# # Second-phase Strassen operands: renumbering of two activation blocks, with the Vector and Scalar queues reordered around the last leaf products

A Trainium2 kernel in raw Bass, reviewed for correctness before it was run.

## The reference

~~~python
import numpy as np
import jax
import jax.numpy as jnp
def _softmax(x, axis=-1):
    return jax.nn.softmax(x, axis=axis)
def _gelu(x):
    return jax.nn.gelu(x, approximate=True)
def _silu(x):
    return jax.nn.silu(x)
def _sigmoid(x):
    return jax.nn.sigmoid(x)
def _layernorm(x, axis=-1, eps=1e-05):
    m = jnp.mean(x, axis=axis, keepdims=True)
    v = jnp.var(x, axis=axis, keepdims=True)
    return (x - m) / jnp.sqrt(v + eps)
def _scatter_add(tgt, idx, src, axis=0):
    return tgt.at[idx].add(src)
def _segment_sum(src, seg, n):
    return jax.ops.segment_sum(src, seg, n)
kernel_name = 'mk_cond_resid_d4_seqx_r4_f276be'
def setup_inputs(seed: int=0):
    np.random.seed(seed)
    _w = jnp.asarray
    def _rec_inputs():
        import jax
        import jax.numpy as jnp
        _rk = jax.random.key(seed)
        x = -7.109e-05 + 0.9999 * jax.random.normal(jax.random.fold_in(_rk, 1), (32, 64, 1024), jnp.float32)
        _lenS = 64 - jax.random.randint(jax.random.fold_in(_rk, 7), (32,), 0, max(1, 64 // 4) + 1, jnp.int32)
        _lenS2 = 64 - jax.random.randint(jax.random.fold_in(_rk, 8), (32,), 0, max(1, 64 // 4) + 1, jnp.int32)
        itok_B_0_15 = jax.random.randint(jax.random.fold_in(_rk, 11), (32,), 0, 16, jnp.int32)
        itok_B_0_2 = jax.random.randint(jax.random.fold_in(_rk, 12), (32,), 0, 3, jnp.int32)
        itok_B_3_7 = jax.random.randint(jax.random.fold_in(_rk, 13), (32,), 3, 8, jnp.int32)
        return (x, itok_B_0_15, itok_B_0_2, itok_B_3_7)
    x, itok_B_0_15, itok_B_0_2, itok_B_3_7 = _rec_inputs()
    def _L0_cond_setup():
        import jax, jax.numpy as jnp
        import numpy as np
        NUM_CONDITIONS = 16
        IN_CH = 64
        OUT_CH = 64
        B = 64
        T = 1024
        key = jax.random.key(seed)
        k_x, k_w, k_c = jax.random.split(key, 3)
        x = jax.random.normal(k_x, (B, IN_CH, T), dtype=jnp.float32)
        bound = float(np.sqrt(6.0 / IN_CH))
        weights = jax.random.uniform(k_w, (NUM_CONDITIONS, IN_CH, OUT_CH), dtype=jnp.float32, minval=-bound, maxval=bound)
        condition = jax.random.randint(k_c, (B,), 0, NUM_CONDITIONS, dtype=jnp.int64)
        return {'x': x, 'weights': weights, 'condition': condition}
    _L0_cond_all = _L0_cond_setup()
    _L0_cond_in = {k: v for k, v in _L0_cond_all.items() if k in ('weights',)}
    del _L0_cond_all
    def _L1_cond_setup():
        import jax, jax.numpy as jnp
        import numpy as np
        B, C, T = (64, 64, 1024)
        S, D = (16, 64)
        key = jax.random.key(seed)
        k1, k2, k3 = jax.random.split(key, 3)
        x = jax.random.normal(k1, (B, C, T), dtype=jnp.float32)
        condition = jax.random.randint(k2, (B,), 0, S, dtype=jnp.int64)
        bound = float(np.sqrt(6.0 / C))
        weights = jax.random.uniform(k3, (S, C, D), dtype=jnp.float32, minval=-bound, maxval=bound)
        return {'x': x, 'condition': condition, 'weights': weights}
    _L1_cond_all = _L1_cond_setup()
    _L1_cond_in = {k: v for k, v in _L1_cond_all.items() if k in ('weights',)}
    del _L1_cond_all
    def _L2_cond_setup():
        import jax, jax.numpy as jnp
        import numpy as np
        B, S, D_IN, D_OUT = (4, 512, 1024, 1024)
        R, NUM_LABELERS = (32, 5)
        LORA_SCALING = 16 / 32
        key = jax.random.key(seed)
        k1, k2, k3, k4, k5 = jax.random.split(key, 5)
        x = jax.random.normal(k1, (B, S, D_IN), dtype=jnp.float32)
        labeler_index = jax.random.randint(k2, (B,), 0, NUM_LABELERS, dtype=jnp.int64)
        W = jax.random.normal(k3, (D_OUT, D_IN), dtype=jnp.float32) * 0.02
        lora_A = jax.random.normal(k4, (NUM_LABELERS, D_IN, R), dtype=jnp.float32) * 0.02
        lora_B_w = jax.random.normal(k5, (D_OUT, R), dtype=jnp.float32) * 0.02
        return {'x': x, 'labeler_index': labeler_index, 'W': W, 'lora_A': lora_A, 'lora_B_w': lora_B_w}
    _L2_cond_all = _L2_cond_setup()
    _L2_cond_in = {k: v for k, v in _L2_cond_all.items() if k in ('W', 'lora_A', 'lora_B_w')}
    del _L2_cond_all
    def _L3_cond_setup():
        import jax, jax.numpy as jnp
        import numpy as np
        MAX_LORAS, OUT, IN = (8, 1024, 1024)
        B, S = (4, 512)
        key = jax.random.key(seed)
        k1, k2, k3 = jax.random.split(key, 3)
        x = jax.random.normal(k1, (B, S, IN), dtype=jnp.float32)
        weight = jax.random.normal(k2, (MAX_LORAS, OUT, IN), dtype=jnp.float32) * 0.02
        adapter_ids = jax.random.randint(k3, (B,), 0, MAX_LORAS, dtype=jnp.int32)
        return {'x': x, 'weight': weight, 'adapter_ids': adapter_ids}
    _L3_cond_all = _L3_cond_setup()
    _L3_cond_in = {k: v for k, v in _L3_cond_all.items() if k in ('weight',)}
    del _L3_cond_all
    return {'x': x, 'itok_B_0_15': itok_B_0_15, 'itok_B_0_2': itok_B_0_2, 'itok_B_3_7': itok_B_3_7, 'L0_cond_weights': _L0_cond_in['weights'], 'L1_cond_weights': _L1_cond_in['weights'], 'L2_cond_W': _L2_cond_in['W'], 'L2_cond_lora_A': _L2_cond_in['lora_A'], 'L2_cond_lora_B_w': _L2_cond_in['lora_B_w'], 'L3_cond_weight': _L3_cond_in['weight']}
def reference(x, itok_B_0_15, itok_B_0_2, itok_B_3_7, L0_cond_weights, L1_cond_weights, L2_cond_W, L2_cond_lora_A, L2_cond_lora_B_w, L3_cond_weight):
    import jax
    import jax.numpy as jnp
    def _L0_cond_ref(x, weights, condition):
        import jax, jax.numpy as jnp
        import numpy as np
        NUM_CONDITIONS = 16
        IN_CH = 64
        OUT_CH = 64
        B = 64
        T = 1024
        W = weights[condition]
        return jnp.einsum('bct,bcd->bdt', x, W)
    def _L1_cond_ref(x, condition, weights):
        import jax, jax.numpy as jnp
        import numpy as np
        B, C, T = (64, 64, 1024)
        S, D = (16, 64)
        W = weights[condition]
        return jnp.einsum('bct,bcd->bdt', x, W)
    def _L2_cond_ref(x, labeler_index, W, lora_A, lora_B_w):
        import jax, jax.numpy as jnp
        import numpy as np
        B, S, D_IN, D_OUT = (4, 512, 1024, 1024)
        R, NUM_LABELERS = (32, 5)
        LORA_SCALING = 16 / 32
        base = jnp.einsum('bsi,oi->bso', x, W)
        labelers_A = lora_A[labeler_index]
        low = jnp.einsum('bsi,bir->bsr', x, labelers_A)
        delta = jnp.einsum('bsr,or->bso', low, lora_B_w) * LORA_SCALING
        return base + delta
    def _L3_cond_ref(x, weight, adapter_ids):
        import jax, jax.numpy as jnp
        import numpy as np
        MAX_LORAS, OUT, IN = (8, 1024, 1024)
        B, S = (4, 512)
        w = weight[adapter_ids]
        return jnp.einsum('bsi,boi->bso', x, w)
    x = x + _L0_cond_ref(x, L0_cond_weights, itok_B_0_15)
    x = x + _L1_cond_ref(x, itok_B_0_15, L1_cond_weights)
    x = x + _L2_cond_ref(x, itok_B_0_2, L2_cond_W, L2_cond_lora_A, L2_cond_lora_B_w)
    x = x + _L3_cond_ref(x, L3_cond_weight, itok_B_3_7)
    return x
_drawn_inputs = setup_inputs
def setup_inputs(seed=0):
    import zlib
    import numpy as np
    out = dict(_drawn_inputs(seed))
    spreads = {}
    factors = {}
    for name, (base, spread) in spreads.items():
        noise = np.random.default_rng([zlib.crc32(name.encode()), seed]).standard_normal(out[name].shape)
        drawn = base * np.exp(spread * noise) if base else spread * noise
        out[name] = jnp.asarray(drawn.astype(out[name].dtype))
    for name, factor in factors.items():
        out[name] = (out[name] * factor).astype(out[name].dtype)
    return out
~~~

## The kernel before

This version passed the check below.

Parts that the change does not touch are left out, as marked.

~~~python
import contextlib
import functools
import itertools
import numpy as np
import concourse.bass as bass
from concourse import mybir
F32 = mybir.dt.float32
F32R = mybir.dt.float32r
I32 = mybir.dt.int32
ALU = mybir.AluOpType
ACT = mybir.ActivationFunctionType
AX = mybir.AxisListType
P = 128
B, T, D = 32, 64, 1024
NC_, NL, R, NA = 16, 5, 32, 8
KT = D // P
PAIRS = B // 2
CH = 4
CT = B * T // CH
CB = B // CH
CP = PAIRS // CH
OPERANDS = 6
SLOTS = B // 2 + NA // 2
SURE = B // 2
ENDS = SURE - 1
LOOK = 2
RAW = 4
SEL = 4
RING = 12
UNIT = 2 * D
HALF = KT // 2
WARM = 18
CELLS = 616
BATCH0, BATCH1, SINGLE = (0, 5), (5, 5), (10, 1)
LOAD_A, LOAD_B = (11, 1), (12, 1)
THIS = (13, 4)
PLACE_A, PLACE_B, NEXT_A = (17, 2), (19, 2), (21, 2)
NEXT_B = PLACE_A
MORE = (23, 1)
END_AT = 2
WORD = 24
N_SLOTS, N_ACTIVE, ADAPTER = 0, 1, 2
HEAD = 16
PLACES = (PLACE_A, NEXT_A, PLACE_B)
AHEAD = {PLACE_A: 0, NEXT_A: 1, PLACE_B: 2}
C_E, C_B, C_TRI, C_AHEAD, C_PUT, C_SLOT = 0, NA, NA + B, NA + 2 * B, NA + 2 * B + 3, NA + 2 * B + 6
C_SIZE = C_SLOT + 3
# ... lines 48 to 59 left out
def build(nc, xt, indices, w0t, w1, wt, lora_a, lora_b, w3t, plan_c, eye_c, out):
# ... lines 61 to 90 left out
    b_split = sb("b_split", [P, D], F32R, offset=stage_at + 4 * D)
    low = sb("low", [P, CT], F32, offset=st_at)
    a_tab = sb("a_tab", [P, NL, KT, 2, R], F32R, offset=aT_at)
    sel_at = aT_at + 4 * NL * KT * 2 * R
    a_sel = sb("a_sel", [P, SEL, KT, 2, 2, R], F32R, offset=sel_at)
    leaf_sel = sb("leaf_sel", [P, 6, 2, 2 * P], F32R, offset=sel_at)
    b_at = aT_at + 4 * (NL * KT * 2 * R + SEL * KT * 4 * R)
    b_diff = sb("b_diff", [P, CT], F32R, offset=b_at)
    low_split = sb("low_split", [P, 2, CT], F32R, offset=b_at + 4 * CT)
    assert b_at + 4 * 3 * CT <= ring_at
    tiles_of = lambda half: slice(HALF, KT) if half == 1 else slice(0, HALF)
    cols_of = lambda half: slice(D // 2, D) if half == 1 else slice(0, D // 2)
    chunk = lambda c: slice(CT * c, CT * (c + 1))
    four = lambda ap: ap.rearrange("p (k n) -> p k n", k=HALF)
    ring_f = sb("ring_f", [P, RING * UNIT], F32, offset=ring_at)
    def out_block(half, c):
        return xT[:, tiles_of(half), chunk(c)]
    w_slot = lambda w: (1, 0, 2, 1, 2, 1)[w]
    x_slot = lambda n: (3, 4, 5, 3, 4, 5, 3, 4, 5, 4, 3, 4, 5, 3)[n]
    hi_of = lambda q: four(ring[:, 2 * UNIT * q:2 * UNIT * q + UNIT])
    lo_of = lambda q: four(ring[:, 2 * UNIT * q + UNIT:2 * UNIT * (q + 1)])
    raw_of = lambda q: four(ring_f[:, 2 * UNIT * q + UNIT:2 * UNIT * (q + 1)])
    both_of = lambda q: ring[:, 2 * UNIT * q:2 * UNIT * (q + 1)].rearrange("p (t k n) -> p t k n", t=2, k=HALF)
    kw = four(raw[:, 0:2, :].rearrange("p a n -> p (a n)"))
    stg = four(raw[:, 2:4, :].rearrange("p a n -> p (a n)"))
    b_raw = raw[:, 0, :]
    b_less = raw[:, 1, 0:CT]
    leaf_b_raw = raw[:, 1, CT:CT + 2 * P]
    a_raw = raw[:, 2:4, :].rearrange("p a n -> p (a n)")[:, 0:NL * KT * R]
    w1t, w2t, keep, b11 = out_block(2, 2), out_block(2, 3), out_block(1, 3), out_block(1, 2)
    later = w2t
    kw_flat, stg_flat = (raw[:, n:n + 2, :].rearrange("p a n -> p (a n)") for n in (0, 2))
    s1_flat = ring_f[:, (2 * w_slot(4) + 1) * UNIT:(2 * w_slot(4) + 2) * UNIT]
    flat_block = lambda src, a, half: src[a:a + 1, 2 - half:3 - half].rearrange("a b p k n -> p (a b k n)")
    diagonal_of = lambda ap: ap.rearrange("p (k m n) -> p (k m) n", k=HALF, n=P)[:, 0:HALF * HALF:HALF + 1, :]
    eye4 = eye[:, 0:P].unsqueeze(1).to_broadcast([P, HALF, P])
    t4_of = lambda j: out_block(2, j)
    x10_raw = raw_of(1)
    a22 = raw_of(0)
    quarter = lambda o, i: a22[:, 2 * (i - 1):2 * i, 2 * P * (o - 1):2 * P * o]
    as_leaf_w = lambda ap: ap.rearrange("p (k n) -> p k n", k=2)
    first_unit = [as_leaf_w(ring[:, D // 2 * n:D // 2 * (n + 1)]) for n in range(4)]
    a22_r = four(ring[:, UNIT:2 * UNIT])
    quarter_r = lambda o, i: a22_r[:, 2 * (i - 1):2 * i, 2 * P * (o - 1):2 * P * o]
    LEAF_RAW = {"A11": (1, 1), "A12": (1, 2), "A21": (2, 1), "A22": (2, 2),
                "S1": (2, 2), "S2": (2, 2), "S3": (2, 1), "S4": (1, 2)}
    leaf_w_raw = lambda name: quarter(*LEAF_RAW[name])
    sel_part = lambda n: leaf_sel[:, n, :, :]
    leaf_w = {"A11": (sel_part(0), quarter_r(1, 1)), "S1": (sel_part(1), sel_part(2)), "A12": (sel_part(3), sel_part(4)),
              "S2": (sel_part(5), quarter_r(2, 2)), "S3": (first_unit[2], quarter_r(2, 1)),
              "S4": (first_unit[3], quarter_r(1, 2)), "A22": (first_unit[0], first_unit[1])}
    block4 = lambda i, j: t4_of(j - 1)[:, 2 * (i - 1):2 * i, :]
    leaf_x_raw = {"B11": block4(1, 1), "T1": block4(1, 1), "T3": block4(1, 2), "B21": block4(2, 1), "T4": block4(2, 1),
                  "B22": block4(2, 2), "T2": block4(2, 2)}
    LEAF_UNITS = {"B11": 10, "T1": 11, "B21": 6, "T3": 7, "T2": 8, "B22": 9, "T4": 2}
    x_parts = lambda u: [ring[:, UNIT * u + D * n:UNIT * u + D * (n + 1)].rearrange("p (k n) -> p k n", k=2) for n in range(2)]
    leaf_x = {name: x_parts(u) for name, u in LEAF_UNITS.items()}
    LEAF = (("L1", "A11", "B11"), ("L5", "S1", "T1"), ("L2", "A12", "B21"), ("L6", "S2", "T2"), ("L3", "S4", "B22"),
            ("L7", "S3", "T3"), ("L4", "A22", "T4"))
    nth = lambda order, name: order.index(name) + 1
    in_w_hi = functools.partial(nth, ("A22", "A12", "A11", "S1", "S3", "S2", "S4"))
    in_x_hi = functools.partial(nth, ("B11", "T1", "B21", "T3", "B22", "T2", "T4"))
    in_leaf_w = functools.partial(nth, ("lo A22", "S1", "lo S1", "S3", "S2", "lo A12", "S4", "lo A11", "lo S3", "lo S2", "lo S4"))
    in_leaf_x = functools.partial(nth, ("lo B11", "T1", "T3", "lo T1", "lo B21", "lo T3", "lo B22", "T2", "T4", "lo T2", "lo T4"))
    def unit(g, part):
        return ring[:, g * UNIT + part * D:g * UNIT + (part + 1) * D]
    ps = [nc.alloc_psum_tensor(f"ps{i}", [P, 2, 512], F32) for i in range(4)]
    ps_low = ps[2]
    l2_banks = [ps[i][:, j, :] for i in (0, 1, 3) for j in range(2)]
    NB = len(l2_banks)
    LEAF_AT = 4 * HALF
    def ps_l2(phase, j, o):
        return l2_banks[(HALF * (2 * phase + j) + o) % NB]
    ps_x, ps_y, ps_z = ([l2_banks[(LEAF_AT + 2 * n + o) % NB] for o in range(2)] for n in range(3))
# ... lines 165 to 174 left out
    END_COLS = (slice(0, 512), slice(512, 768), slice(768, D))
    def end_acc(p, part):
        return (acc(p)[:, 0, :], acc(p)[:, 1, 0:256], acc(1 - p)[:, 1, 256:512])[part]
    TAIL = (slice(768, 896), slice(896, D))
    def tail_ps(p, half):
        return (acc(p)[:, 1, 0:128], acc(1 - p)[:, 1, 0:128])[half]
    def end_ps(p, part):
        return (acc(1 - p)[:, 0, :], acc(p)[:, 0, 0:256])[part]
    events = []
    low_events = lambda c: [("low", c, n) for n in range(CP)]
    events += [("P1", 0, o) for o in range(HALF)] + [("P1", 1, 0), ("P1", 1, 1)] + low_events(0)
    events += [("C11", 0, o) for o in range(HALF)] + [("P1", 1, 2), ("P1", 1, 3)] + low_events(1)
    events += [("C11", 1, o) for o in range(HALF)]
    for j in range(2):
        events += [(name, j, o) for name in ("P6", "P7") for o in range(HALF)]
    events += [(name, 0, o) for name, _, _ in LEAF for o in range(2)]
    for j in range(2):
        events += low_events(2 + j)
        events += [(name, j, o) for name in ("C22", "C12") for o in range(HALF)]
    at_event = {e: n + 1 for n, e in enumerate(events)}
    x_last = [("low", 0, 3), ("low", 1, 3), ("C11", 0, 3), ("C11", 1, 3), ("P6", 0, 3), ("P7", 0, 3), ("P6", 1, 3), ("P7", 1, 3),
              ("C22", 0, 1), ("low", 2, 3), ("C12", 0, 3), ("C22", 1, 1), ("low", 3, 3), ("C12", 1, 3)]
    x_before = lambda n: {8: ("L5", 0, 1), 9: ("L3", 0, 1), 10: ("L7", 0, 1), 11: x_last[9], 12: x_last[8],
                          13: x_last[10]}.get(n) or x_last[n - 3]
    w_last = [("P1", 1, 3), ("C11", 1, 3), ("P6", 1, 3), ("P7", 1, 3), ("C22", 1, 1), ("C12", 1, 3)]
    w_before = lambda w: max(v for v in range(w) if w_slot(v) == w_slot(w))
    IN_STG = ("a", "B12_0", "B11_1", "B11_0", "B11_1 again")
    in_stg = lambda name: 16 * (IN_STG.index(name) + 1)
    sem = {}
    def s(name):
        if name not in sem:
            sem[name] = nc.alloc_semaphore(name)
        return sem[name]
    def wait_l2(eng, event):
        eng.wait_ge(s("l2"), at_event[event])
    def x3_split(slot, k, start, n):
        at_slot = 2 * P * (slot % 2) + start
        return aT[:, 0, k, at_slot:at_slot + n]
    def r_tile(h):
        return aT[:, 1, 2 * h:2 * h + 2, :].rearrange("p k n -> p (k n)")
    tab = aT[:, 1, HALF:KT, :].rearrange("p k (c n) -> p (k c) n", n=P)
    def in_two(ap):
# ... lines 217 to 225 left out
    def slot_word(eng, slot):
        return eng.value_load(plan[0:1, HEAD + slot:HEAD + slot + 1], min_val=0, max_val=2 ** WORD - 1)
    def get(word, field):
        return (word >> field[0]) & (2 ** field[1] - 1)
    def batches(word):
# ... lines 231 to 248 left out
    with nc.Block() as block:
        @block.sync
        def _(sp):
            block_of = lambda src, a, half: src[a:a + 1, 2 - half:3 - half].rearrange("a b p k n -> p (a b k) n")
            x_block = lambda half, c: block_of(xt, c, half)
            w_block = lambda out_half, in_half: block_of(wt, 2 - out_half, in_half)
            def load_x(n, half, c):
                if n >= 3:
                    wait_l2(sp, x_before(n))
                sp.dma_start(raw_of(x_slot(n)), x_block(half, c)).then_inc(s(f"x_in{n}"), 16)
            def load_w(w, out_half, in_half):
                if w >= 3:
                    wait_l2(sp, w_last[w_before(w)])
                sp.dma_start(raw_of(w_slot(w)), w_block(out_half, in_half)).then_inc(s(f"w_in{w}"), 16)
            def load_stg(half, c):
                sp.dma_start(stg, x_block(half, c)).then_inc(s("stg"), 16)
            def load_kw(src):
                sp.dma_start(kw, src).then_inc(s("kw"), 16)
            def load_keep(c):
                sp.dma_start(keep, x_block(2, c)).then_inc(s("keep"), 16)
            for k in range(HALF):
                one = slice(k, k + 1)
                sp.dma_start(raw_of(w_slot(0))[:, one, :], w_block(1, 1)[:, one, :]).then_inc(s(f"w_in0_{k}"), 16)
                if k:
                    sp.dma_start(raw_of(x_slot(0))[:, one, :], x_block(1, 0)[:, one, :]).then_inc(s(f"x_in0_{k}"), 16)
                if k == 1:
                    sp.dma_start(w1_s, w1).then_inc(s("w1"), 16)
                    sp.dma_start(w0_s, w0t).then_inc(s("w0"), 16)
            load_x(1, 1, 1)
            sp.dma_start(a_raw, lora_a).then_inc(s("stg"), 16)
            load_x(2, 2, 0)
            sp.dma_start(b_raw, lora_b).then_inc(s("kw"), 16)
            load_w(1, 1, 2)
            sp.dma_start(w1t, w_block(2, 1)).then_inc(s("w1t"), 16)
            sp.dma_start(w2t, w_block(1, 1)).then_inc(s("w2t"), 16)
            def load_later(half, c):
                sp.dma_start(later, x_block(half, c)).then_inc(s("later"), 16)
            sp.wait_ge(s("b_split"), 4)
            sp.wait_ge(s("leaf_b"), 3)
            load_kw(w_block(2, 2))
            load_x(3, 2, 1)
            load_keep(2)
            sp.wait_ge(s("a_tab"), 2)
            load_stg(1, 2)
            sp.dma_start(b11, x_block(1, 0)).then_inc(s("b11"), 16)
            sp.wait_ge(s("seed"), HALF)
            sp.dma_start(t4_of(0), x_block(2, 0)).then_inc(s("B21_0"), 16)
            wait_l2(sp, ("C11", 1, 3))
            sp.dma_start(a22, w_block(2, 2)).then_inc(s("a22"), 16)
            sp.wait_ge(s("x_lo"), HALF * 6)
            load_keep(3)
            sp.wait_ge(s("w_lo"), HALF * 4)
            load_later(1, 3)
            sp.wait_ge(s("T4"), 1)
            load_stg(1, 1)
            sp.wait_ge(s("T3"), 2)
            load_later(2, 1)
            sp.wait_ge(s("T4"), 2)
            sp.wait_ge(s("x_lo"), HALF * 7)
            load_stg(1, 0)
            load_w(4, 1, 1)
            wait_l2(sp, w_last[3])
            sp.dma_start(x10_raw, x_block(2, 2)).then_inc(s("x_in10"), 16)
            load_x(9, 1, 2)
            sp.wait_ge(s("x_lo"), HALF * 9)
            load_stg(1, 1)
            sp.wait_ge(s("w_lo"), HALF * 6)
            load_kw(x_block(2, 3))
            load_x(12, 1, 3)
            def load_adapter(n, t0):
                e = sp.value_load(plan[0:1, bass.ds(n + ADAPTER, 1)], min_val=0, max_val=NA - 1)
                for t in range(t0, t0 + HALF):
                    sp.wait_ge(s("w_lo"), n * KT + (t + WBASE - RAW + 1))
                    src = w3t[bass.ds(e, 1), t * P:(t + 1) * P, :].rearrange("a p (q n) -> p (a q) n", q=2)
                    sp.dma_start(adapter_raw(t), src).then_inc(s(f"raw{t % RAW}"), 16)
            def first_adapters(k, t0):
                e = head(sp, ADAPTER + k, 0, NA - 1)
                for t in range(t0, t0 + HALF):
                    if k == 0 and t < RAW:
                        sp.wait_ge(s("x_lo"), HALF * (12 if t < 2 else 14))
                    else:
                        sp.wait_ge(s("w_lo"), KT * k + t + WBASE - RAW + 1)
                    src = w3t[bass.ds(e, 1), t * P:(t + 1) * P, :].rearrange("a p (q n) -> p (a q) n", q=2)
                    sp.dma_start(adapter_raw(t), src).then_inc(s(f"raw{t % RAW}"), 16)
            def store(p, word, name, summed=False):
                rows, single = batches(word), get(word, SINGLE)
                with sp.If(single < 1):
                    for h in range(2):
# ... lines 337 to 398 left out
        def _(pool):
# ... lines 400 to 450 left out
            w_eyes(a22, "A22")
            pool.wait_ge(s("stg"), in_stg("B11_0"))
            pool.dma_start(stg_flat, flat_block(xt, 2, 1), accum_op=ALU.add).then_inc(s("T1"), 16)
            pool.wait_ge(s("w_in4"), 16)
            pool.dma_start(s1_flat, kw_flat, accum_op=ALU.add).then_inc(s("S1_sum"), 16)
# ... lines 456 to 458 left out
            pool.tensor_tensor(v, v, eye4, ALU.add).then_inc(s("S1"), 1)
            pool.wait_ge(s("stg"), in_stg("B11_1 again"))
            pool.dma_start(stg_flat, flat_block(xt, 3, 1), accum_op=ALU.add).then_inc(s("T1"), 16)
            pool.wait_ge(s("low_lo"), 2 * CH)
            pool.wait_ge(s("low_hi"), 5 * CH)
# ... lines 464 to 496 left out
        def _(act):
            act.dma_start(raw_of(x_slot(0))[:, 0, :], xt[0, 1, :, 0, :]).then_inc(s("x_in0_0"), 16)
            act.dma_start(eye[:, :], eye_c).then_inc(s("eye"), 16)
            act.dma_start(toks[:, :, :], indices).then_inc(s("toks"), 16)
# ... lines 501 to 505 left out
            def x_hi(n, src, ks=slice(0, HALF)):
                act.activation(hi_of(x_slot(n))[:, ks, :], src[:, ks, :], ACT.Copy).then_inc(s("x_hi"), ks.stop - ks.start)
            halves = (slice(0, 2), slice(2, HALF))
            def w_loaded(w):
                act.wait_ge(s(f"w_in{w}"), 16)
                for ks in halves:
                    w_hi(w, raw_of(w_slot(w)), ks)
            def x_loaded(n):
                act.wait_ge(s(f"x_in{n}"), 16)
                for ks in halves:
                    x_hi(n, raw_of(x_slot(n)), ks)
            def x_from(n, src, name, value):
                act.wait_ge(s(name), value)
                if src is not None:
                    wait_l2(act, x_before(n))
                for ks in halves:
                    x_hi(n, raw_of(x_slot(n)) if src is None else src, ks)
            def select(pair, leaf=None):
                if leaf:
                    wait_l2(act, leaf)
                elif pair >= SEL:
                    wait_l2(act, ("low", (pair - SEL) // CP, (pair - SEL) % CP))
                for h in range(2):
                    b = 2 * pair + h
# ... lines 530 to 536 left out
            def low_cols(c):
                wait_l2(act, ("low", c, CP - 1))
                act.activation(low[:, :].rearrange("p (j n) -> p j n", n=P), low_parts_of(1), ACT.Copy).then_inc(s("low_cols"), 1)
            def low_highs(c):
                j = c % 2
                act.wait_ge(s("low_sum"), c + 1)
                if c >= 2:
                    wait_l2(act, ("L4" if j == 0 else "L3", 0, 1))
                for h, src, dst, n in ((0, 0, 0, 2), (1, 2, 2, 1), (1, 2, 0, 2), (0, 0, 3, 1), (1, 2, 3, 1)):
                    act.activation(of_batch(low_split[R * dst:R * (dst + n), j, :], h),
                                   of_batch(low[R * src:R * (src + n), :], h), ACT.Copy).then_inc(s("low_hi"), 1)
            def copy_out(event, phase, j, dst, name, os=range(HALF)):
                for o in os:
                    wait_l2(act, (event, j, o))
                    act.activation(dst[:, o, :], ps_l2(phase, j, o), ACT.Copy).then_inc(s(name), 1)
            t1 = lambda j, os=range(HALF): copy_out("P1", 0, j, out_block(2, j), "t1", os)
            c11 = lambda j, os=range(HALF): copy_out("C11", 0, j, out_block(1, j), "c11", os)
            u2 = lambda j, os=range(HALF): copy_out("P6", 1, j, out_block(1, j + 2), "u2", os)
            u3 = lambda j, os=range(HALF): copy_out("P7", 1, j, out_block(2, j + 2), "u3", os)
            def seed(j, os):
                for o in os:
                    act.wait_ge(s("t1"), HALF * j + o + 1)
                    act.wait_ge(*bank_free(nth_bank(1, j, o)))
                    act.activation(ps_l2(1, j, o), out_block(2, j)[:, o, :], ACT.Copy).then_inc(s("seed"), 1)
            def leaf_w_hi(name):
                act.activation(leaf_w[name][0], leaf_w_raw(name), ACT.Copy).then_inc(s("leaf_w_hi"), 1)
# ... lines 563 to 588 left out
            act.wait_ge(s("w_in0_0"), 16)
            act.activation(hi_of(w_slot(0))[:, 0, P:], raw_of(w_slot(0))[:, 0, P:], ACT.Copy).then_inc(s("w_hi_off"), 1)
            act.wait_ge(s("A11"), 1)
            act.activation(hi_of(w_slot(0))[:, 0, 0:P], raw_of(w_slot(0))[:, 0, 0:P], ACT.Copy).then_inc(s("w_hi"), 1)
            for k in range(1, HALF):
                one = slice(k, k + 1)
# ... lines 595 to 599 left out
            x_loaded(1)
            act.wait_ge(s("stg"), in_stg("a"))
            act.activation(a_tab[:, :, :, 0, :].rearrange("p l k r -> p (l k) r"),
                           a_raw.rearrange("p (a r) -> p a r", r=R), ACT.Copy).then_inc(s("a_tab"), 1)
            x_loaded(2)
            act.wait_ge(s("mm"), 2)
            for e in range(2):
                rows = slice(T * e, T * (e + 1))
                act.activation(mix_tab_of(rows, e), by_parity(ps_low[rows, :, :])[:, :, :, e, :], ACT.Copy).then_inc(s("mix_tab"), 1)
            act.wait_ge(s("kw"), 16)
            act.activation(b_split[:, :], b_raw, ACT.Copy, scale=0.5).then_inc(s("b_split"), 1)
            w_loaded(1)
# ... lines 612 to 638 left out
            act.wait_ge(s("A22"), HALF)
            wait_l2(act, ("low", 1, 3))
            for name in ("A22", "A12", "A11"):
                leaf_w_hi(name)
# ... lines 643 to 653 left out
            seed(1, last_two)
            x_from(7, keep, "T3", 2)
            u3(0, (3,))
            leaf_x_hi("B11", x_last[5])
            act.wait_ge(s("x_lo"), HALF * 8)
            u2(1, first_two)
            leaf_x_hi("T1", x_last[5], "T1")
            u2(1, last_two)
            leaf_x_hi("B21", x_last[6])
            leaf_x_hi("T3", x_last[6], "T3")
            act.wait_ge(s("T4"), 2)
            u3(1)
            leaf_x_hi("B22", x_last[7])
            leaf_seed()
            leaf_x_hi("T2", x_last[7], "T2")
            act.wait_ge(s("leaf_x"), in_leaf_x("lo T2"))
            leaf_out("L5", ps_z, out_block(2, 1)[:, 2:4, :], "R22")
            leaf_x_hi("T4", w_last[3], "T4")
            x_from(8, stg, "T1", 16)
            leaf_out("L6", ps_y, out_block(2, 1)[:, 0:2, :], "U2")
            w_from(4, None, "S1", 1)
            for pair in range(8, 12):
                select(pair, ("L6", 0, 1))
            x_from(10, x10_raw, "x_in10", 16)
            x_loaded(9)
            wait_l2(act, ("L4", 0, 1))
            w_from(5, kw, "S4", 16)
            low_out(2)
            for pair in range(12, 16):
                select(pair)
            x_from(11, stg, "T1", 32)
            x_loaded(12)
            x_from(13, kw, "kw", 48)
            low_out(3)
            def adapter_hi(t, dst, count8):
                act.wait_ge(s("a_eye"), count8 + (t + 1))
                act.activation(dst, adapter_raw(t), ACT.Copy).then_inc(s("w_hi"), 1)
            wait_l2(act, ("C22", 1, 1))
            for t in range(HALF):
                adapter_hi(t, in_two(unit(KT + t, 0)), 0)
            def slot_hi(i, word, tiles=(0, KT)):
                which = batches(word)
                ks = slice(*tiles)
                if i:
                    act.wait_ge(s("steps"), BEFORE3 + KT * (i - 1))
                for h in range(2):
                    act.activation(x3_split(i, ks, h * T, T), xT[:, ks, bass.ds(which[h] * T, T)], ACT.Copy).then_inc(s("s_hi"), 1)
            def rows_hi(p):
                for h in range(2):
# ... lines 703 to 705 left out
            def mixed_cols(p, word):
                single = get(word, SINGLE)
                with act.If(single < 1):
                    for h in range(2):
# ... lines 710 to 797 left out
        def _(dve):
            as_f32 = lambda ap: ap.bitcast(F32)
            dve.wait_ge(s("x_in0_0"), 16)
            dve.tensor_copy(hi_of(x_slot(0))[:, 0, :], raw_of(x_slot(0))[:, 0, :]).then_inc(s("x_hi"), 1)
            dve.wait_ge(s("eye"), 16)
            def plus_eye(n):
# ... lines 804 to 824 left out
            halves = (slice(0, 2), slice(2, HALF))
            def w_los(w, src):
                for ks in halves:
                    w_lo(w, src, ks)
            def x_los(n, src=None):
                for ks in halves:
                    x_lo(n, src, ks)
            def t3(j):
                dve.wait_ge(s("keep"), 16 * (j + 1))
                if j == 0:
                    dve.wait_ge(s("stg"), in_stg("B12_0"))
                else:
                    dve.wait_ge(s("later"), 16)
                dve.tensor_tensor(keep, keep, later if j else stg, ALU.add).then_inc(s("T3"), 1)
            def t2(j):
                dve.wait_ge(s("T3"), j + 1)
                if j == 0:
                    dve.wait_ge(s("b11"), 16)
                else:
                    dve.wait_ge(s("stg"), in_stg("B11_1"))
                dve.tensor_tensor(stg, stg if j else b11, keep, ALU.add).then_inc(s("T2"), 1)
            def t4(j):
                if j == 0:
# ... lines 848 to 851 left out
                dve.wait_ge(s("T2"), j + 1)
                dve.tensor_tensor(t4_of(j), later if j else t4_of(0), stg, ALU.add).then_inc(s("T4"), 1)
            def leaf_w_sum(name, a, b, op):
                dve.tensor_tensor(leaf_w_raw(name), a, b, op).then_inc(s("leaf_w"), 1)
# ... lines 856 to 891 left out
            def s2():
                dve.wait_ge(s("w1t"), 16)
                dve.wait_ge(s("w2t"), 16)
                dve.wait_ge(s("kw"), 32)
                dve.tensor_tensor(kw, w1t, kw, ALU.subtract).then_inc(s("S2"), 1)
                dve.wait_ge(s("S2"), 1)
                dve.tensor_tensor(kw, kw, w2t, ALU.subtract).then_inc(s("S2"), 1)
            def s3():
                dve.wait_ge(s("S2"), 2)
                dve.tensor_tensor(w2t, w2t, w1t, ALU.subtract).then_inc(s("S3"), 1)
            def add_out(event, phase, j, src, dst, name, os=range(HALF)):
                for o in os:
                    wait_l2(dve, (event, j, o))
                    dve.tensor_tensor(dst[:, o, :], ps_l2(phase, j, o), src[:, o, :], ALU.subtract).then_inc(s(name), 1)
            c22 = lambda j: add_out("C22", 2, j, out_block(2, j + 2), out_block(2, j + 2), "c22")
            c12 = lambda j: add_out("C12", 2, j, out_block(1, j + 2), out_block(1, j + 2), "c12")
# ... lines 908 to 920 left out
            def plan_steps():
# ... lines 922 to 1061 left out
                yield
            def take(n=None):
                for _ in itertools.islice(making, n):
                    pass
# ... lines 1066 to 1095 left out
            w_los(1, raw_of(w_slot(1)))
            dve.wait_ge(s("kw"), 16)
            dve.tensor_tensor(b_less, b_raw[:, cols_of(1)], b_raw[:, cols_of(2)], ALU.subtract).then_inc(s("b_less"), 1)
            dve.tensor_tensor(leaf_b_raw, b_raw[:, 0:2 * P], b_raw[:, 2 * P:4 * P], ALU.subtract).then_inc(s("leaf_b"), 1)
# ... lines 1100 to 1133 left out
            leaf_w_rest()
            x_los(7, keep)
            t4(1)
            leaf_x_lo("B11")
            leaf_x_sum("T1", block4(1, 2), block4(1, 1), ALU.subtract, "lo B11")
            leaf_x_sum("T3", block4(2, 2), block4(1, 2), ALU.subtract, "T1")
            leaf_x_lo("T1")
            mix_twice()
            take(3)
            leaf_x_lo("B21")
            leaf_x_lo("T3")
            take(3)
            leaf_x_lo("B22")
            leaf_x_sum("T2", block4(2, 2), block4(1, 1), ALU.subtract, "lo B22")
            leaf_x_sum("T4", block4(2, 1), block4(2, 2), ALU.subtract, "T2")
            leaf_x_lo("T2")
            v11, v21, v12, v22 = (out_block(2, 2 + j)[:, 2 * q:2 * q + 2, :] for j in range(2) for q in range(2))
            r11, r21, r12, r22 = (out_block(2, j)[:, 2 * q:2 * q + 2, :] for j in range(2) for q in range(2))
            leaf_add(None, tiles2(r22), v22, r22, "V22", ("R22", 1))
            leaf_x_lo("T4")
            leaf_add("L2", ps_x, v11, r11, "R11", ("u3", 1))
            x_los(8, stg)
            w_los(4, raw_of(w_slot(4)))
            leaf_add("L7", ps_y, r22, r22, "U3", ("V22", 1))
            leaf_add(None, tiles2(r12), v12, r12, "V12", ("U2", 1))
            x_los(10, x10_raw)
            leaf_add("L4", ps_y, v21, r21, "R21")
            x_los(9)
            leaf_add("L3", ps_z, r12, r12, "R12", ("V12", 1))
            take()
            w_los(5, kw)
            low_parts(2)
            c22(0)
            x_los(11, stg)
            x_los(12)
            c12(0)
            x_los(13, kw)
            low_parts(3)
            c22(1)
            def adapter_lo(tiles, n, unit_of):
                for t in range(*tiles):
                    dve.wait_ge(s("w_hi"), n * KT + (WBASE + t + 1))
                    dve.tensor_tensor(in_two(unit_of(t, 1)), adapter_raw(t), as_f32(in_two(unit_of(t, 0))), ALU.subtract)\
                       .then_inc(s("w_lo"), 1)
            adapter_lo((0, HALF), 0, lambda t, part: unit(KT + t, part))
            c12(1)
            adapter_lo((HALF, KT), 0, lambda t, part: unit(t - HALF, part))
            dve.wait_ge(s("tab_hi"), 1)
            dve.tensor_tensor(tab[:, :, T:P], mix_tab.rearrange("p (c n) -> p c n", n=T), as_f32(tab[:, :, 0:T]), ALU.subtract)\
               .then_inc(s("tab_lo"), 1)
            n_slots = head(dve, N_SLOTS, SURE, SLOTS)
            def rows_lo(p, r_hi):
                for h in range(2):
# ... lines 1187 to 1190 left out
            def mixed_sum(p, word, cols, name):
                single = get(word, SINGLE)
                with dve.If(single < 1):
                    for h in range(2):
# ... lines 1195 to 1245 left out
        def _(pe):
# ... lines 1247 to 1255 left out
            def leaf(nth, dst, start, ready=None, extra=()):
# ... lines 1257 to 1260 left out
                for o in range(2):
# ... lines 1262 to 1272 left out
                    last.then_inc(s("l2"), 1)
            def main(w, n, dst, o, start, stop, ks=range(HALF)):
                whole_wait = o == 0
                qw, qx = w_slot(w), x_slot(n)
# ... lines 1277 to 1286 left out
            def product(w, n, phase, j, start, stop, ready, os=range(HALF)):
                for o in os:
                    if start:
                        place_free(phase, j, o)
                    else:
                        pe.wait_ge(s(ready), HALF * j + o + 1)
                    main(w, n, ps_l2(phase, j, o), o, start, stop).then_inc(s("l2"), 1)
            def low_rank(c, upper, lower):
                if c:
                    pe.wait_ge(s("low_sum"), c)
# ... lines 1297 to 1317 left out
            def delta1(j, phase, o):
                return delta(b_split, D // 2 + P * o, j, ps_l2(phase, j, o)).then_inc(s("l2"), 1)
            def delta2(j, phase, o, stop=True):
                return delta(b_split, P * o, j, ps_l2(phase, j, o), stop).then_inc(s("l2"), 1)
            w, x = (hi_of(w_slot(0)), lo_of(w_slot(0))), (hi_of(x_slot(0)), lo_of(x_slot(0)))
            for k in range(HALF):
# ... lines 1324 to 1350 left out
            for j in range(2):
                low_rank(j, j, 2 + j)
                for o in range(HALF):
                    pe.wait_ge(s("t1"), HALF * j + o + 1)
                    main(1, 2 + j, ps_l2(0, j, o), o, False, False)
                    if o:
                        if o == 1:
                            low_ready(j)
                        delta1(j, 0, o - 1)
                delta1(j, 0, HALF - 1)
                if j == 0:
                    product(0, 1, 0, 1, True, True, None, (2, 3))
            for j in range(2):
                product(2, 4 + 2 * j, 1, j, False, True, "seed")
                product(3, 5 + 2 * j, 1, j, False, True, "u2")
            leaf(0, ps_x, True, lambda o: bank_free(LEAF_AT + o))
            leaf(1, ps_z, True, lambda o: bank_free(LEAF_AT + 4 + o), (b_split, 2 * P, 1))
            leaf(2, ps_x, False, lambda o: (s("leaf_seed"), o + 1), (b_split, 0, 0))
            leaf(3, ps_y, False, lambda o: (s("leaf_seed"), o + 1))
            leaf(4, ps_z, False, lambda o: (s("R22"), o + 1), (leaf_b, 0, 1))
            leaf(5, ps_y, False, lambda o: (s("U2"), o + 1))
            leaf(6, ps_y, False, lambda o: (s("U3"), o + 1), (b_split, 2 * P, 0))
            for j in range(2):
                for o in range(HALF):
                    place_free(2, j, o)
                    if o == 2:
                        low_rank(2 + j, 9 + 3 * j, 10 + 3 * j)
                    p5 = (4, 8 + 3 * j, ps_l2(2, j, o), o)
                    if o < HALF - 1:
                        main(*p5, True, False)
                main(*p5, True, False, (0, 1))
                low_ready(2 + j)
                delta2(j, 2, 0)
                main(*p5, False, False, (2, 3))
                for o in range(1, HALF):
                    delta2(j, 2, o)
                for o in range(HALF):
                    pe.wait_ge(s("c22"), HALF * j + o + 1)
                    last = main(5, 10 + 3 * j, ps_l2(2, j, o), o, False, False)
                    if j == 1:
                        last.then_inc(s("steps"), 1)
                    delta(b_diff, P * o, j, ps_l2(2, j, o)).then_inc(s("l2"), 1)
            def slot_record(i):
                return record(slot_word(pe, i))
            def record(word):
                return (pe.snap(get(word, THIS) * KT), [ring_place(pe, word, f) for f in (PLACE_A, PLACE_B)],
                        get(word, SINGLE))
            def products(i, mine, passes, tiles):
                count8, offs, _ = mine
                for k in range(*tiles):
                    if i == 0 and k == HALF:
                        pe.wait_ge(s("s_lo"), 4)
                    pe.wait_ge(s("w_lo"), count8 + (k + 1 + WBASE - KT))
                    off = offs[k // HALF] + (k % HALF) * UNIT
                    for j, (start, part) in enumerate(passes):
                        first_lo = len(passes) - 1 if start == P else 0
                        if i and k == 0 and start and j == first_lo:
# ... lines 1408 to 1414 left out
            PAIR, ALONE = ((0, 0), (0, 1), (P, 0)), ((T, 0), (T, 1))
# ... lines 1416 to 1422 left out
            def mix(p, single, st_count=None, lo_count=None):
# ... lines 1424 to 1434 left out
                with pe.Else():
                    mixed(0, mixed_ps[0], True, False)
                    mixed(1, mixed_ps[0], False, True).then_inc(s("mixed"), 1)
            def mix_last(p, part):
                pe.wait_ge(s("end_st"), 3)
# ... lines 1440 to 1540 left out
_OUT = (B, T, D)
def kernel(x, itok_B_0_15, itok_B_0_2, itok_B_3_7, L0_cond_weights, L1_cond_weights, L2_cond_W,
# ... lines 1543 to 1563 left out
    args = {n: nc.dram_tensor(n, a.shape, mybir.dt.from_np(a.dtype), kind="ExternalInput").ap() for n, a in arrays.items()}
    args["out"] = nc.dram_tensor("out", _OUT, F32, kind="ExternalOutput").ap()
# ... lines 1566 to 1568 left out
~~~

## The change

The two activation blocks of chunk 2 are renumbered so that their numbers follow the order in which they are split into high and low parts: x9 becomes the half-2 block staged in `raw_of(1)`, and x10 the half-1 block. The slot map, last-use table, loads and PE operand numbers follow the new numbering. The Vector queue splits x10 and w5 earlier and runs `low_parts(2)` before the remaining routing-plan steps, which now fill later gaps. The Scalar queue prepares x11 ahead of the last four adapter selections, because the PE needs x11 first.

~~~diff
--- before.py
+++ after.py
@@ -105,9 +105,9 @@
     ring_f = sb("ring_f", [P, RING * UNIT], F32, offset=ring_at)
     def out_block(half, c):
         return xT[:, tiles_of(half), chunk(c)]
     w_slot = lambda w: (1, 0, 2, 1, 2, 1)[w]
-    x_slot = lambda n: (3, 4, 5, 3, 4, 5, 3, 4, 5, 4, 3, 4, 5, 3)[n]
+    x_slot = lambda n: (3, 4, 5, 3, 4, 5, 3, 4, 5, 3, 4, 4, 5, 3)[n]
     hi_of = lambda q: four(ring[:, 2 * UNIT * q:2 * UNIT * q + UNIT])
     lo_of = lambda q: four(ring[:, 2 * UNIT * q + UNIT:2 * UNIT * (q + 1)])
     raw_of = lambda q: four(ring_f[:, 2 * UNIT * q + UNIT:2 * UNIT * (q + 1)])
     both_of = lambda q: ring[:, 2 * UNIT * q:2 * UNIT * (q + 1)].rearrange("p (t k n) -> p t k n", t=2, k=HALF)
@@ -124,9 +124,9 @@
     flat_block = lambda src, a, half: src[a:a + 1, 2 - half:3 - half].rearrange("a b p k n -> p (a b k n)")
     diagonal_of = lambda ap: ap.rearrange("p (k m n) -> p (k m) n", k=HALF, n=P)[:, 0:HALF * HALF:HALF + 1, :]
     eye4 = eye[:, 0:P].unsqueeze(1).to_broadcast([P, HALF, P])
     t4_of = lambda j: out_block(2, j)
-    x10_raw = raw_of(1)
+    x9_raw = raw_of(1)
     a22 = raw_of(0)
     quarter = lambda o, i: a22[:, 2 * (i - 1):2 * i, 2 * P * (o - 1):2 * P * o]
     as_leaf_w = lambda ap: ap.rearrange("p (k n) -> p k n", k=2)
     first_unit = [as_leaf_w(ring[:, D // 2 * n:D // 2 * (n + 1)]) for n in range(4)]
@@ -192,11 +192,11 @@
         events += low_events(2 + j)
         events += [(name, j, o) for name in ("C22", "C12") for o in range(HALF)]
     at_event = {e: n + 1 for n, e in enumerate(events)}
     x_last = [("low", 0, 3), ("low", 1, 3), ("C11", 0, 3), ("C11", 1, 3), ("P6", 0, 3), ("P7", 0, 3), ("P6", 1, 3), ("P7", 1, 3),
-              ("C22", 0, 1), ("low", 2, 3), ("C12", 0, 3), ("C22", 1, 1), ("low", 3, 3), ("C12", 1, 3)]
-    x_before = lambda n: {8: ("L5", 0, 1), 9: ("L3", 0, 1), 10: ("L7", 0, 1), 11: x_last[9], 12: x_last[8],
-                          13: x_last[10]}.get(n) or x_last[n - 3]
+              ("C22", 0, 1), ("C12", 0, 3), ("low", 2, 3), ("C22", 1, 1), ("low", 3, 3), ("C12", 1, 3)]
+    x_before = lambda n: {8: ("L5", 0, 1), 9: ("L7", 0, 1), 10: ("L3", 0, 1), 11: x_last[10], 12: x_last[8],
+                          13: x_last[9]}.get(n) or x_last[n - 3]
     w_last = [("P1", 1, 3), ("C11", 1, 3), ("P6", 1, 3), ("P7", 1, 3), ("C22", 1, 1), ("C12", 1, 3)]
     w_before = lambda w: max(v for v in range(w) if w_slot(v) == w_slot(w))
     IN_STG = ("a", "B12_0", "B11_1", "B11_0", "B11_1 again")
     in_stg = lambda name: 16 * (IN_STG.index(name) + 1)
@@ -307,10 +307,10 @@
             sp.wait_ge(s("x_lo"), HALF * 7)
             load_stg(1, 0)
             load_w(4, 1, 1)
             wait_l2(sp, w_last[3])
-            sp.dma_start(x10_raw, x_block(2, 2)).then_inc(s("x_in10"), 16)
-            load_x(9, 1, 2)
+            sp.dma_start(x9_raw, x_block(2, 2)).then_inc(s("x_in9"), 16)
+            load_x(10, 1, 2)
             sp.wait_ge(s("x_lo"), HALF * 9)
             load_stg(1, 1)
             sp.wait_ge(s("w_lo"), HALF * 6)
             load_kw(x_block(2, 3))
@@ -673,16 +673,16 @@
             leaf_out("L6", ps_y, out_block(2, 1)[:, 0:2, :], "U2")
             w_from(4, None, "S1", 1)
             for pair in range(8, 12):
                 select(pair, ("L6", 0, 1))
-            x_from(10, x10_raw, "x_in10", 16)
-            x_loaded(9)
+            x_from(9, x9_raw, "x_in9", 16)
+            x_loaded(10)
             wait_l2(act, ("L4", 0, 1))
             w_from(5, kw, "S4", 16)
             low_out(2)
+            x_from(11, stg, "T1", 32)
             for pair in range(12, 16):
                 select(pair)
-            x_from(11, stg, "T1", 32)
             x_loaded(12)
             x_from(13, kw, "kw", 48)
             low_out(3)
             def adapter_hi(t, dst, count8):
@@ -1155,17 +1155,18 @@
             x_los(8, stg)
             w_los(4, raw_of(w_slot(4)))
             leaf_add("L7", ps_y, r22, r22, "U3", ("V22", 1))
             leaf_add(None, tiles2(r12), v12, r12, "V12", ("U2", 1))
-            x_los(10, x10_raw)
+            x_los(9, x9_raw)
+            x_los(10)
             leaf_add("L4", ps_y, v21, r21, "R21")
-            x_los(9)
+            w_los(5, kw)
             leaf_add("L3", ps_z, r12, r12, "R12", ("V12", 1))
-            take()
-            w_los(5, kw)
             low_parts(2)
+            take(2)
             c22(0)
             x_los(11, stg)
+            take()
             x_los(12)
             c12(0)
             x_los(13, kw)
             low_parts(3)
@@ -1373,9 +1374,9 @@
             for j in range(2):
                 for o in range(HALF):
                     place_free(2, j, o)
                     if o == 2:
-                        low_rank(2 + j, 9 + 3 * j, 10 + 3 * j)
+                        low_rank(2 + j, 10 + 2 * j, 9 + 4 * j)
                     p5 = (4, 8 + 3 * j, ps_l2(2, j, o), o)
                     if o < HALF - 1:
                         main(*p5, True, False)
                 main(*p5, True, False, (0, 1))
@@ -1385,9 +1386,9 @@
                 for o in range(1, HALF):
                     delta2(j, 2, o)
                 for o in range(HALF):
                     pe.wait_ge(s("c22"), HALF * j + o + 1)
-                    last = main(5, 10 + 3 * j, ps_l2(2, j, o), o, False, False)
+                    last = main(5, 9 + 4 * j, ps_l2(2, j, o), o, False, False)
                     if j == 1:
                         last.then_inc(s("steps"), 1)
                     delta(b_diff, P * o, j, ps_l2(2, j, o)).then_inc(s("l2"), 1)
             def slot_record(i):
~~~

## The check

The check is the build for the chip, then a run in the instruction-level simulator with its race detector on. The run must end, and the outputs must be finite and agree with the reference within bounds. The ways it can end:

A. it passes
B. a data race: two accesses to the same memory (SBUF, PSUM or DRAM) that nothing orders, a PSUM bank conflict among them
C. a semaphore race: a wait that different increments can meet, or an increment or clear that is not ordered with a wait and can change what the wait sees
D. deadlock or hang: instructions wait on each other for ever, whether the build finds the cycle, the simulator stops, or the run times out
E. NaN or inf turns up in an output or on the way
F. wrong values: finite, but they differ from the reference by more than the check allows
G. a read of memory that was never written or still holds another tile's data, or an access out of bounds
H. the build refuses the kernel: no space, an operand or instruction that the hardware rules do not allow, or a check of the builder such as low-precision accumulation
I. the chip stops the program with an error

## The review, before the run

**Renaming.**
- New x9 is block (2,2), slot 3, source `raw_of(1)`. New x10 is block (1,2), slot 4.
- `low_rank(2 + j, 10 + 2 * j, 9 + 4 * j)` gives (10, 9) and (12, 13). `main(5, 9 + 4 * j)` gives 9 and 13. These are the same blocks as before.
- Every visible use of `x10_raw` and `x_in10` follows the rename.

**Slot reuse.**
- Slot 3 is units 6 and 7 (B21, T3), last read by L7. Slot 4 is units 8 and 9 (T2, B22), last read by L3. `x_before` has 9 on L7 and 10 on L3, which is right.
- x11 reuses slot 4 after `x_last[10]` = ("low", 2, 3). x10 is read only by `low_rank`, so this is enough.
- x13 reuses slot 3 after `x_last[9]` = ("C12", 0, 3), the last `main(5, 9)`.
- x12 still follows x8 in slot 5.
- `x_from` waits on `x_before` only when `src` is given. All three staged blocks (9, 11, 13) pass one.

**`raw_of(1)` is unit 3, which is also w5's low part.**
- The x9 load waits for `w_last[3]`.
- `w_los(5, kw)` moved earlier but still follows `x_los(9, x9_raw)` on the same queue.
- ACT's read of `x9_raw` precedes its w5 work, which DVE waits for.
- w5's high part overwrites T4 in unit 2 only after `wait_l2(act, ("L4", 0, 1))`.

**Counts.**
- `x_hi` and `x_lo` now rise in numerical order: 40 after x9, 44 after x10, 48 after x11. The waits for `HALF * 9`, `HALF * 12` and `HALF * 14` keep their meaning.

**The doubtful place is the omitted body of `low_rank`.**
- In every earlier call `lower` had the larger number. If the body waits only for `HALF * (lower + 1)`, chunk 2 now waits for 40, while x10 is complete only at 44.
- Another wait covers this. `low_rank(2, …)` runs at `o == 2`, after `place_free(2, 0, 2)`.
- That bank is `l2_banks[(16 + 2) % 6]` = bank 0, which is `ps_y[0]`. Its last reader is `leaf_add("L4", ps_y, v21, r21, "R21")`.
- The new DVE order is `x_los(9)`, `x_los(10)`, then that `leaf_add`. Any R21 increment therefore follows x10's low part.
- Separate waits for `upper` and `lower` would also be correct.

**Deadlock.**
- `x_los(10)` before R21 needs the x10 load, which needs L3. L3 does not need R21.
- `w_los(5)` before `leaf_add("L3", …)` needs ACT's w5, which needs L4 and S4. L4 needs U3, produced earlier. R12 is first needed to free bank 2 (`ps_z[0]`) at j = 1.
- `low_parts(2)` needs PE's chunk 2 low products and ACT's `low_out(2)`. Neither waits for plan steps in the visible code.
- x11 ahead of `select(12..15)` needs T1 at 32 and ("low", 2, 3). Those selections already wait through ("low", 2, 3).
- `load_x(12)` waits for w5's split and ("C22", 0, 1), both reachable before `x_los(12)`.

**Plan steps.**
- They now run beside `low_parts(2)`, `c22(0)` and `x_los(11)`. The visible PE, ACT and SP code of this stretch shows no plan operation, so no engine there appears to need the result.
- SP first reads the plan after `load_x(12)`, and DVE drains the steps before `x_los(12)`.
- The residual risk is plan scratch that aliases memory reused here. `CELLS = 616` would not fit in the 512-column `low`, and `low_split` is live through the leaf products.

**PSUM and numerics.**
- Bank assignment, start flags and matmul operands are unchanged. The PSUM page's rule against simultaneous access to one bank and quadrant is still met through `place_free`.
- The hi/lo arithmetic is the same, so no values should move.

The least trusted place is `low_rank`'s operand wait, then the hidden plan scratch.

A 83%, B 6%, C 1%, D 4%, E 1%, F 3%, G 1%, H 1%, I 0%.

Forecast: A

## The result

The version failed with a data race.

~~~text
RaceCondition: Single-core race (core 0)
WRITE(ring_51) without proper synchronization with prior op READ(ring_f_69) which is DVE instruction #151, but this WRITE is only synchronized with DVE instructions through #148.
Prior Instruction I-11466 : DVE TensorTensor out=[dt.float32r@ring_51_set+14336:[[24576, 128], [1, 1024]]] in=[dt.float32@ring_f_69_set+6144:[[24576, 128], [1, 1024]], dt.float32@ring_51_set+12288:[[24576, 128], [1, 1024]]] op=AluOpType.subtract  update:S[x_lo]+=2
Current Instruction I-11478 : DVE TensorTensor out=[dt.float32r@ring_51_set+6144:[[24576, 128], [1, 1024]]] in=[dt.float32@raw_52_set:[[4096, 128], [1, 1024]], dt.float32@ring_51_set+4096:[[24576, 128], [1, 1024]]] op=AluOpType.subtract  update:S[w_lo]+=2
~~~

## The repair

A later version passed the same check. Against the failing version:

~~~diff
--- before.py
+++ after.py
@@ -1153,18 +1153,19 @@
             leaf_x_lo("T4")
             leaf_add("L2", ps_x, v11, r11, "R11", ("u3", 1))
             x_los(8, stg)
             w_los(4, raw_of(w_slot(4)))
             leaf_add("L7", ps_y, r22, r22, "U3", ("V22", 1))
             leaf_add(None, tiles2(r12), v12, r12, "V12", ("U2", 1))
             x_los(9, x9_raw)
             x_los(10)
             leaf_add("L4", ps_y, v21, r21, "R21")
+            dve.wait_ge(s("x_lo"), HALF * 10)
             w_los(5, kw)
             leaf_add("L3", ps_z, r12, r12, "R12", ("V12", 1))
             low_parts(2)
             take(2)
             c22(0)
             x_los(11, stg)
             take()
             x_los(12)
             c12(0)
~~~

## Why

**The two instructions.** `UNIT` is 2·1024 = 2048 elements.
- In the prior instruction, `ring_f` +6144 is the start of unit 3, which is `raw_of(1)`, now `x9_raw`. Ring +12288 and +14336 are units 6 and 7, the high and low parts of slot 3, and `x_slot(9)` is 3. This is the first half (1024 elements) of `x_los(9, x9_raw)`, matching `update:S[x_lo]+=2`.
- In the current instruction, ring +4096 is unit 2 and ring +6144 is unit 3, the high and low parts of slot 1, and `w_slot(5)` is 1. The other input is `raw`, from its start, which is `kw`. This is the first half of `w_los(5, kw)`.

The second therefore overwrites the staged x9 block that the first reads. It is a write after a read, and both are Vector instructions. The detector does not take place in the queue as completion; it wants an explicit drain between the two, or a wait on a semaphore that the reader, or a later Vector instruction, raises.

**Why no wait covers it.** After the change the Vector order is `x_los(9, x9_raw)`, `x_los(10)`, `leaf_add("L4", …)`, `w_los(5, kw)`. The visible waits on that path reach back only to earlier Vector work:
- The Scalar engine prepares w5's high part after `wait_l2(act, ("L4", 0, 1))`. The PE's L4 needs `(s("U3"), o + 1)`, which comes from `leaf_add("L7", …)`, ahead of `x_los(9)`. The increment of `S4`, for which `w_from(5, kw, "S4", 16)` also waits, is in lines left out.
- `leaf_add("L4", …)` depends on the same PE event.
- x10's load waits for L3, and `sp.wait_ge(s("x_lo"), HALF * 9)` covers only x0 to x8.

None of these shows x9's split complete. The tool agrees: the write is known to follow Vector instructions only through #148, and the read is #151. Which instruction #148 is cannot be counted, because the body of `leaf_add` is left out. The `U3` chain fits a point just before #151.

**Why the old version passed.** The same hazard existed there: `x_los(10, x10_raw)` read unit 3 and `w_los(5, kw)` later wrote it. Between them stood `leaf_add("L4", …)`, `x_los(9)`, `leaf_add("L3", …)` and `take()`. The change moved `leaf_add("L3", …)` and `take()` behind `w_los(5, kw)`. The visible wait of the L3 step, `("V12", 1)`, names work issued before the read. The likeliest cover was therefore a wait inside the plan steps that `take()` ran, on a Vector increment later than the read. Their body is left out, so this is an inference. The renumbering did not create the overlap, since block (2,2) was already staged in unit 3.

**The repair.** It has one line, `dve.wait_ge(s("x_lo"), HALF * 10)`, directly before `w_los(5, kw)`. `HALF` is 4, so the value is 40. Each block adds 4, `x_los` in two steps of 2, and in the new numbering the Vector queue splits x9 after x0 to x8 and before x10. The first 40 are thus x0 to x9, and reaching 40 means that both halves of x9's split have completed. A wait for 38 would leave the second half open.

This is a cure: it waits on the completion of the very instruction that reads the bytes. It cannot block the queue, since everything it needs is issued earlier. The later version with only this line added passed, so the other moves in the change need no repair.

## On a chip

Harm on a chip looks unlikely, though nothing shown measures this write-after-read case. The Trainium skill's page "VectorE: DVE Perf Modes" measures stale same-engine read-after-write with no semaphore and says that one intervening Vector instruction removes it; here the code puts the second half of x9's split, `x_los(10)` and `leaf_add("L4", …)` between the read and the write.

## The review in hindsight

The review found the right memory, "`raw_of(1)` is unit 3, which is also w5's low part", and the right pair of instructions. It then closed the suspicion with "`w_los(5, kw)` moved earlier but still follows `x_los(9, x9_raw)` on the same queue." That step assumed that order in the Vector queue counts as ordering between two Vector instructions.

The visible code says otherwise. `s2()` puts `dve.wait_ge(s("S2"), 1)` between two consecutive Vector subtractions on `kw`, and `t2` waits with `dve.wait_ge(s("T3"), j + 1)` for a Vector result. Both are reads after writes; `s3()` also waits with `dve.wait_ge(s("S2"), 2)` before it overwrites `w2t`, which the second of those subtractions reads. In these places the kernel does not lean on queue order. Looking for a wait on an increment made at or after `x_los(9)` would have found none among the printed lines up to `w_los(5, kw)`.

The review also asked what the moved `take()` delays, but not what ordering is lost when it no longer stands before `w_los(5, kw)`. Its renaming, slot reuse and deadlock findings are consistent with the repaired version passing with one added wait.

## What to carry to other kernels

When two Vector instructions touch the same bytes and at least one writes them, look for a wait or an explicit drain between them; the race detector did not accept queue order here, even for a write after a read. When a change moves work out from between such a pair, ask whether a wait inside the moved work was what ordered them. For each buffer that is both a staging area and a later destination, name the increment of its last reader and the wait that needs that value.
